# A change to a kernel

A Trainium2 kernel in raw Bass. Each change is traced through the code before it is run; then its result is given, and at the end why.

## The inputs

The reference program's inputs, by name, type and shape:

~~~text
x: float32 [64, 64, 256]
ctx_512: float32 [64, 64, 64]
L0_attn_Wq: float32 [16, 256, 16]
L0_attn_bq: float32 [16, 16]
L0_attn_Wk: float32 [4, 256, 16]
L0_attn_bk: float32 [4, 16]
L0_attn_Wv: float32 [4, 256, 16]
L0_attn_bv: float32 [4, 16]
L0_xattn_Wc: float32 [256, 256]
L0_xattn_bc: float32 [256]
L0_ffn_gate_weight: float32 [64, 256]
L0_ffn_Wg: float32 [64, 176, 256]
L0_ffn_Wu: float32 [64, 176, 256]
L0_ffn_Wd: float32 [64, 256, 176]
L0_ffn_Sg: float32 [352, 256]
L0_ffn_Su: float32 [352, 256]
L0_ffn_Sd: float32 [256, 352]
~~~

## The kernel

This version passes the check below. Parts that the changes do not touch are left out, as marked.

~~~python
import concourse.bass as bass
from concourse import mybir
from contextlib import ExitStack
F32 = mybir.dt.float32
BF16 = mybir.dt.bfloat16
I32 = mybir.dt.int32
U32 = mybir.dt.uint32
ALU = mybir.AluOpType
ACT = mybir.ActivationFunctionType
AX = mybir.AxisListType
B, S, E = 64, 64, 256
H, G, D = 16, 4, 16
NT = B * S // 128
GT = 4
NG = NT // GT
# ... lines 16 to 21 left out
FIRST, LAST = -12, 2 * NT + 10
# ... lines 23 to 35 left out
NB = NT * 128 // BT // 2
# ... lines 37 to 56 left out
class Ring:
    def __init__(self, uses):
        self.uses = uses
        self.at = {name: j for j, (name, _) in enumerate(uses)}
    def bank(self, name):
        return self.at[name] % NR
    def filled(self, name):
        return self.at[name] + 1
    def saved(self, name):
        j = self.at[name]
        who = self.uses[j][1]
        return who, sum(w == who for _, w in self.uses[:j + 1])
    def emptied(self, name):
        j = self.at[name] - NR
        return self.saved(self.uses[j][0]) if j >= 0 else None
# ... lines 72 to 76 left out
    return slice(NE * h, NE * (h + 1))
def weight_rows(g):
    h = 1 - (g - NG) // (NG // 2)
    return slice(NE * h, NE * (h + 1))
def half_blocks(g):
    i = (g - NG) % (NG // 2)
    return slice(GBL * i, GBL * (i + 1))
def half_cols(g):
    i = (g - NG) % (NG // 2)
    return slice(TOK * i, TOK * (i + 1))
def is_self(g):
    return 0 <= g < NG
def is_cross(g):
    return NG <= g < 2 * NG
def crossed(m):
    return NT <= m < 2 * NT
def routed(g):
    return NG <= g < 2 * NG
def ring_uses():
    uses = []
    for m in range(FIRST, LAST):
        if crossed(m - 2):
            uses.append((("OT", m - 2), "act"))
# ... lines 100 to 106 stand in the diff
            if is_self((m + 3) // 4):
                uses.append((("Q1", (m + 3) // 4), "act"))
            if is_cross((m + 3) // 4):
                uses.append((("XT1", (m + 3) // 4), "act"))
            if routed((m - 9) // 4):
                uses.append((("LT", (m - 9) // 4), "dve"))
            if routed((m - 13) // 4):
                uses.append((("WP", (m - 13) // 4), "dve"))
        elif m % 4 == 2:
            if is_self((m + 6) // 4):
                uses.append((("XT1", (m + 6) // 4), "act"))
            if is_self((m + 2) // 4):
                uses.append((("VT", (m + 2) // 4), "act"))
        elif m % 4 == 3:
            if 0 <= (m + 5) // 4 < 2 * NG:
                uses.append((("K", (m + 5) // 4), "act"))
            if routed((m - 7) // 4):
                uses += [(("XN0", (m - 7) // 4), "act"), (("XN1", (m - 7) // 4), "act")]
        else:
            if is_self((m + 4) // 4):
                uses.append((("Q0", (m + 4) // 4), "act"))
            if is_cross((m + 4) // 4):
                uses.append((("XT0", (m + 4) // 4), "act"))
            if routed((m - 8) // 4):
                uses.append((("LP", (m - 8) // 4), "act"))
    return uses
GE = 5
MC = [(0, 128), (128, 128), (256, MS - 256)]
AT = {2 * NT + k: (k,) for k in range(8)} | {2 * NT + 8: (8, 9)}
SAVED = 6
SOON = SAVED + 4
def attention_phase(nc, ctx, mem, w):
    def sem(name):
        return ctx.enter_context(nc.semaphore(f"a_{name}"))
    X, ident, ident_bf, mask, half_pow, zeros = (mem[k] for k in ("X", "ident", "ident_bf", "mask", "half_pow", "zeros"))
# ... lines 142 to 147 stand in the diff
                         "tmp2", "t8", "wa", "rmv", "rst", "rrstd", "rnmr"))
    s_in, s_x0, s_x, s_ctx, n_in, n_x = (w[k] for k in ("s_in", "s_x0", "s_x", "s_ctx", "n_in", "n_x"))
    s_st = sem("ln_stats")
    s_mv = sem("ln_meanvar")
    s_ve = sem("ln_vareps")
    s_pw = sem("ln_power")
    s_rs = sem("ln_rstd")
    s_xh = sem("ln_out")
# ... lines 156 to 161 stand in the diff
    s_vb = sem("values_cross")
    s_sc = sem("scores")
    s_mx = sem("score_max")
    s_sub = sem("score_shift")
    s_exp = sem("exp")
    s_pv = sem("pv")
    s_rc = sem("recip")
    s_att = sem("att")
    s_res = sem("residual")
    s_b = sem("bias_added")
    s_bq = sem("bias_scaled")
    s_zd = sem("dram_zeroed")
    s_c2 = [sem(f"ctx_groups{k}") for k in range(2)]
    s_rst = sem("route_stats")
    s_rmv = sem("route_meanvar")
    s_rve = sem("route_vareps")
    s_rpw = sem("route_power")
    s_rrs = sem("route_rstd")
    s_xn = sem("route_ln_out")
    s_row = [sem(f"rows_stored{k}") for k in range(2)]
    s_wst = [sem(f"weights_stored{k}") for k in range(2)]
    s_kept = sem("kept_scores")
    s_scaled = sem("scaled_scores")
# ... lines 185 to 199 left out
    saver = {"act": s_act, "dve": s_dve}
    ring = Ring(ring_uses())
    KDMA = 16 * H
    def bank(name):
        return banks[ring.bank(name)]
    def saved(name):
        who, count = ring.saved(name)
        return saver[who], count
    def emptied(name):
        who, count = ring.emptied(name)
        return saver[who], count
    with nc.Block() as block:
        @block.sync
        def _(sp):
            def block_keys(g):
                if is_self(g):
                    sp.wait_ge(s_k, g + 1)
                else:
                    sp.wait_ge(*saved(("K", g)))
# ... lines 219 to 229 left out
            def late_inputs():
                sp.dma_start(w["wc_sb"][:], w["wc"].rearrange("(c p) n -> p c n", p=128)).then_inc(s_ctx, 16)
# ... lines 232 to 241 left out
            rows = w["rows"][0:NT * 128, :].rearrange("(g t p) e -> g p t e", p=128, t=GT)
# ... lines 243 to 249 left out
            for g in range(1, NG):
                sp.dma_start(X[:, g * GT:(g + 1) * GT, :], x_rows[:, g * GT:(g + 1) * GT, :]).then_inc(s_x, 16)
            for g in range(2 * NG):
                if g == 1:
                    sp.wait_ge(s_clr, 1)
                if routed(g - 3):
                    store_rows(g - 3)
                if routed(g - 5):
# ... lines 258 to 261 left out
                if g == 1:
                    late_inputs()
                    sp.dma_start(w["rows"][NT * 128:, :], zeros[0:CAP, 0:E + NE]).then_inc(s_zd, 16)
                if 2 <= g <= NG + 1:
                    zero_rows(g - 2)
            for g in range(2 * NG, 2 * NG + 5):
# ... lines 268 to 272 left out
                if routed(g - 3):
                    store_rows(g - 3)
                if routed(g - 5):
# ... lines 276 to 281 left out
        def _(pe):
            def empty_bank(name):
                if ring.emptied(name):
                    pe.wait_ge(*emptied(name))
                return bank(name)
            def xt(g, v):
# ... lines 288 to 293 left out
                last.then_inc(s_fill, 1)
            def project(name, weight, g):
                out = empty_bank(name)
                pe.wait_ge(*saved(("XT1", g)))
                for c in range(2):
                    last = nc.tensor.matmul(out[:], weight(c), xhT[:, g % 2, c, :], start=c == 0, stop=c == 1)
                last.then_inc(s_fill, 1)
            def keys(g):
                if is_self(g):
                    project(("K", g), lambda c: w["wkv_sb"][:, c, :], g)
                else:
# ... lines 305 to 312 left out
                    last.then_inc(s_fill, 1)
            def queries(g, c):
                project((f"Q{c}", g), lambda e: w["wq_sb"][:, e, 128 * c:128 * (c + 1)], g)
            def values_t(g):
                out = empty_bank(("VT", g))
                pe.wait_ge(*saved(("K", g)))
# ... lines 319 to 321 left out
                last.then_inc(s_fill, 1)
            def scores(m):
                g, t = m // GT, m % GT
                cross = is_cross(g)
                if t == 0:
                    pe.wait_ge(s_kbd, KDMA * (g + 1))
                    pe.wait_ge(*saved(("XT1" if cross else "Q1", g)))
                if m >= 2:
                    pe.wait_ge(s_sub, m - 1)
                for c in range(2):
                    if not cross:
# ... lines 333 to 336 left out
                    for r, b in ((0, 0), (1, 0), (0, 1), (1, 1)):
                        rows = slice(64 * r, 64 * (r + 1))
                        at = 128 * t + 64 * b
                        last = nc.tensor.matmul(Sc[m % 2][64 * b:64 * (b + 1), r, 256 * c:256 * (c + 1)],
                                                qT[rows, g % 2, c, at:at + 64],
                                                kbd[g % 2][rows, c, 2 * t + b].rearrange("p h k -> p (h k)"),
                                                start=cross, stop=True)
                last.then_inc(s_sc, 1)
            def probs_t(m):
                pe.wait_ge(s_exp, m + 1)
                for v in range(2):
# ... lines 348 to 351 left out
                    last.then_inc(s_fill, 1)
            def pv(m):
                g, t = m // GT, m % GT
                if t == 0:
                    if is_cross(g):
                        pe.wait_ge(s_vb, 2 * (g - NG + 1))
                    else:
                        pe.wait_ge(*saved(("VT", g)))
                pe.wait_ge(*saved(("TP1", m)))
# ... lines 361 to 370 left out
            def out_t(m):
# ... lines 372 to 376 left out
                last.then_inc(s_fill, 1)
            def wc(m):
                out = empty_bank(("WC", m))
                pe.wait_ge(*saved(("OT", m)))
                for c in range(2):
                    last = nc.tensor.matmul(out[:, 0:E], oT[:, m % 2, c, :], w["wc_sb"][:, c, :],
                                            start=c == 0, stop=c == 1)
                last.then_inc(s_fill, 1)
            def xn_t(g):
                for c in range(2):
# ... lines 387 to 393 left out
                    last.then_inc(s_fill, 1)
            def logits(g):
                out = empty_bank(("LP", g))
                pe.wait_ge(*saved(("XN1", g)))
# ... lines 398 to 400 left out
                last.then_inc(s_fill, 1)
            def logits_t(g):
                out = empty_bank(("LT", g))
                pe.wait_ge(*saved(("LP", g)))
# ... lines 405 to 407 left out
                last.then_inc(s_fill, 1)
            def weights_t(g):
# ... lines 410 to 420 left out
                last.then_inc(s_fill, 1)
            def shared_up(k):
                i, u = k // 6, k % 6
                (m0, n), half = MC[u // 2], u % 2
                if k == 0:
                    pe.wait_ge(s_shw, 48)
                    pe.wait_ge(s_sub, 2 * NT)
                if u == 0:
                    pe.wait_ge(*saved(("XN1", NG + i)))
# ... lines 430 to 437 left out
            for m in range(FIRST, LAST):
                if 0 <= m - 1 < 2 * NT:
                    pv(m - 1)
                if 0 <= m + 1 < 2 * NT:
                    scores(m + 1)
                if crossed(m - 2):
                    out_t(m - 2)
                if 0 <= m < 2 * NT:
                    probs_t(m)
                if crossed(m - 2):
                    wc(m - 2)
                if m % 4 == 1:
# ... lines 450 to 455 left out
                    if routed((m - 9) // 4):
                        logits_t((m - 9) // 4)
                    if routed((m - 13) // 4):
# ... lines 459 to 464 left out
                elif m % 4 == 3:
                    if 0 <= (m + 5) // 4 < 2 * NG:
                        keys((m + 5) // 4)
                    if routed((m - 7) // 4):
                        xn_t((m - 7) // 4)
                else:
# ... lines 471 to 474 left out
                    if routed((m - 8) // 4):
# ... lines 476 to 479 left out
        def _(act):
            def normalize(g, t):
                act.wait_ge(s_rs, g + 1)
                if g >= 1:
                    act.wait_ge(s_fill, ring.filled((f"XT{t // 2}", g - 1)))
                nc.scalar.activation(xh[:, t, :], X[:, GT * (g % NG) + t, :], ACT.Identity,
                                     bias=nmr[:, g % 2, t:t + 1], scale=rstd[:, g % 2, t:t + 1]).then_inc(s_xh, 1)
            def xt(g, v):
                name = (f"XT{v}", g)
                act.wait_ge(s_fill, ring.filled(name))
                src = bank(name)[:].rearrange("p (t c q) -> p c t q", t=2, c=2)
                cols = slice(256 * v, 256 * (v + 1))
                if is_cross(g):
                    if v == 0:
                        act.wait_ge(s_sc, 4 * (g - 1))
                    nc.scalar.activation(qT[:, g % 2, :, cols].rearrange("p c (t q) -> p c t q", t=2), src,
                                         ACT.Identity, scale=SCALE).then_inc(s_act, 1)
                else:
                    nc.scalar.copy(xhT[:, g % 2, :, cols].rearrange("p c (t q) -> p c t q", t=2), src).then_inc(s_act, 1)
            def keys(g):
                name = ("K", g)
                act.wait_ge(s_fill, ring.filled(name))
                if g >= 1:
                    act.wait_ge(s_kbd, KDMA * g)
                src = bank(name)
                if is_cross(g):
                    for t in (0, 1):
                        last = nc.scalar.copy(kT[:].rearrange("p (u t q) -> p u t q", u=2, t=2)[:, :, t, :],
                                              src[64 * t:64 * (t + 1), 0:256].rearrange("p (u q) -> p u q", u=2))
                    last.then_inc(s_act, 1)
                else:
# ... lines 511 to 515 left out
                    nc.scalar.activation(vT[64:128], src.unsqueeze(2).to_broadcast([64, GB, 2, S]),
                                         ACT.Identity, bias=w["bkv_sb"][64:128, :]).then_inc(s_act, 1)
            def queries(g, c):
# ... lines 519 to 521 left out
                act.wait_ge(s_fill, ring.filled(name))
                nc.scalar.activation(qT[:, g % 2, c, :], bank(name)[:], ACT.Identity,
                                     scale=SCALE, bias=w["bqs_sb"][:, c:c + 1]).then_inc(s_act, 1)
            def values(g):
                name = ("VT", g)
                act.wait_ge(s_fill, ring.filled(name))
# ... lines 528 to 531 left out
                for h in range(2):
                    rows = slice(64 * h, 64 * (h + 1))
                    last = nc.scalar.copy(vbd[rows, g % 2, :, :, h, 0:D],
                                          bank(name)[rows, :].rearrange("p (b g d) -> p b g d", g=G, d=D))
                last.then_inc(s_act, 1)
            def out_t(m):
                name = ("OT", m)
                act.wait_ge(s_fill, ring.filled(name))
                nc.scalar.copy(oT[:, m % 2].rearrange("p c q -> p (c q)"), bank(name)[:, 0:E]).then_inc(s_act, 1)
            def probs(m):
                if m >= 2:
                    act.wait_ge(s_pv, m - 1)
                for v in range(2):
                    name = (f"TP{v}", m)
                    act.wait_ge(s_fill, ring.filled(name))
                    nc.scalar.copy(ET[:, m % 2, 4 * v:4 * v + 4].rearrange("p j q -> p (j q)"),
                                   bank(name)[:]).then_inc(s_act, 1)
            def route_norm(g):
                act.wait_ge(s_rrs, g - NG + 1)
                if g >= NG + 2:
                    act.wait_ge(s_row[g % 2], 16 * ((g - NG) // 2))
                    act.wait_ge(s_fill, ring.filled(("XN1", g - 2)))
                else:
                    act.wait_ge(s_fill, ring.filled(("Q1", g - 2 if g - 2 < NG else NG - 1)))
                for t in range(GT):
                    nc.scalar.activation(xhT[:, g % 2, t // 2, 256 * (t % 2):256 * (t % 2 + 1)],
                                         X[:, GT * (g - NG) + t, :], ACT.Identity,
                                         bias=rnmr[:, g % 2, t:t + 1], scale=rrstd[:, g % 2, t:t + 1]).then_inc(s_xn, 1)
            def xn_t(g):
                for c in range(2):
                    name = (f"XN{c}", g)
                    act.wait_ge(s_fill, ring.filled(name))
                    nc.scalar.copy(xnT[:, c, TOK * (g - NG):TOK * (g - NG + 1)], bank(name)[:]).then_inc(s_act, 1)
            def logits(g):
                name = ("LP", g)
                act.wait_ge(s_fill, ring.filled(name))
                if g >= NG + 1:
                    act.wait_ge(s_fill, ring.filled(("LT", g - 1)))
                nc.scalar.copy(logT[:], bank(name)[0:NE, :]).then_inc(s_act, 1)
            def logit_exp(g):
                act.wait_ge(*saved(("LT", g)))
                nc.scalar.activation(lg[:], lg[:], ACT.Exp).then_inc(s_ex, 1)
            def weights_t(g):
# ... lines 575 to 580 stand in the diff
            def first_keys():
                act.wait_ge(s_k, 1)
                for h in range(HH):
                    src = 16 * (2 + h // HQ)
                    act.dma_start(kbd[0][D * h:D * (h + 1), 1, :, h % HQ, :],
                                  kT[src:src + D, :].rearrange("p (b k) -> p b k", k=S)).then_inc(s_kbd, 16)
            def shared_save(k):
                n, half = MC[k // 2][1], k % 2
                act.wait_ge(s_shu, k + 1)
                nc.scalar.copy(mem["su" if half else "sg"][0:n, k // 2, :], mem["banks"][(k + 2) % 4][0:n, :]).then_inc(s_shs, 1)
            act.wait_ge(s_in, n_in)
            nc.scalar.mul(w["bqs_sb"][:], w["bq_sb"][:], SCALE).then_inc(s_bq, 1)
            act.wait_ge(s_bq, 1)
            for m in range(FIRST, LAST):
                if crossed(m - 2):
# ... lines 596 to 601 stand in the diff
                    route_norm((m - 6) // 4)
                if m % 4 == 0 and is_self((m + 8) // 4):
                    normalize((m + 8) // 4, 0)
                    normalize((m + 8) // 4, 1)
                if m % 4 == 1 and is_self((m + 7) // 4):
                    normalize((m + 7) // 4, 2)
                    normalize((m + 7) // 4, 3)
                if m % 4 == 3 and is_cross((m + 5) // 4):
                    normalize((m + 5) // 4, 0)
                    normalize((m + 5) // 4, 1)
                if m % 4 == 0 and is_cross((m + 4) // 4):
                    normalize((m + 4) // 4, 2)
                    normalize((m + 4) // 4, 3)
                if m % 4 == 1:
                    if is_self((m + 7) // 4):
                        xt((m + 7) // 4, 0)
                elif m % 4 == 2:
                    if is_self((m + 6) // 4):
                        xt((m + 6) // 4, 1)
                elif m % 4 == 3:
                    if 0 <= (m + 5) // 4 < 2 * NG:
                        keys((m + 5) // 4)
                if 0 <= m + 1 < 2 * NT:
                    exp(m + 1)
                if m % 4 == 1:
# ... lines 627 to 630 left out
                    if routed((m - 13) // 4):
# ... lines 632 to 635 left out
                elif m % 4 == 3:
                    if routed((m - 7) // 4):
                        xn_t((m - 7) // 4)
                else:
# ... lines 640 to 643 left out
                    if routed((m - 8) // 4):
# ... lines 645 to 649 left out
        def _(dve):
            def stats(g, t):
# ... lines 652 to 657 left out
                nc.vector.bn_stats(st[:, t, :], X[:, GT * (g % NG) + t, :]).then_inc(s_st, 1)
# ... lines 659 to 661 left out
                dve.wait_ge(s_st, 4 * g + t + 1)
                nc.vector.bn_aggr(mv[:, g % 2, t, :], st[:, t, :]).then_inc(s_mv, 1)
            def shift(m):
                dve.wait_ge(s_sc, m + 1)
                sc = Sc[m % 2][:].rearrange("p r (h k) -> p (r h) k", k=S)
                nc.vector.reduce_max(mx[:, m % 2, :], sc, AX.X).then_inc(s_mx, 1)
                if m >= 2:
                    dve.wait_ge(s_fill, ring.filled(("TP1", m - 2)))
                dve.wait_ge(s_mx, m + 1)
                nc.vector.tensor_tensor(E_[:, m % 2, :].rearrange("p (h k) -> p h k", k=S), sc,
                                        mx[:, m % 2, :].unsqueeze(2).to_broadcast([128, H, S]),
                                        ALU.subtract).then_inc(s_sub, 1)
            def recip(m):
                dve.wait_ge(s_pv, m + 1)
                o = O[:, 0:H * VW].rearrange("p (h v) -> p h v", v=VW)
                nc.vector.reciprocal(rc[:, m % 2, :], o[:, :, D]).then_inc(s_rc, 1)
            def output(m):
                o = O[:, 0:H * VW].rearrange("p (h v) -> p h v", v=VW)
                if crossed(m - 2):
                    dve.wait_ge(s_fill, ring.filled(("OT", m - 2)))
                elif m >= 2:
                    dve.wait_ge(s_res, m - 1)
                dve.wait_ge(s_rc, m + 1)
# ... lines 685 to 699 stand in the diff
                if n % GT == 0 and n >= 2 * GT:
                    dve.wait_ge(s_rrs, n // GT - 1)
                dve.wait_ge(s_rst, n + 1)
                nc.vector.bn_aggr(rmv[:, n // GT % 2, n % GT, :], rst[:, n % GT, :]).then_inc(s_rmv, 1)
            def logits(g):
                i, name = g - NG, ("LT", g)
                dve.wait_ge(s_fill, ring.filled(name))
                lt = bank(name)[:, 0:GT * NE].rearrange("p (t e) -> p t e", e=NE)
                nc.vector.reduce_max(m4[:], lt, AX.X).then_inc(s_m4, 1)
                dve.wait_ge(s_m4, i + 1)
                nc.vector.tensor_tensor(lg[:], lt, m4[:].unsqueeze(2).to_broadcast([128, GT, NE]),
                                        ALU.subtract).then_inc(s_dve, 1)
            def groups(g):
                i = g - NG
                dve.wait_ge(s_ex, i + 1)
                if i >= 1:
                    dve.wait_ge(s_scaled, i)
                nc.vector.reduce_sum(r4[:], lg[:], AX.X).then_inc(s_sm, 1)
                nc.vector.reduce_max(gs[:], lg[:].rearrange("p t (g e) -> p (t g) e", e=NE // NGRP),
                                     AX.X).then_inc(s_sm, 1)
                dve.wait_ge(s_sm, 3 * i + 1)
                nc.vector.reciprocal(r4[:], r4[:]).then_inc(s_sm, 1)
                dve.wait_ge(s_sm, 3 * i + 3)
# ... lines 723 to 734 left out
            def experts(g):
# ... lines 736 to 740 left out
                nc.vector.memset(t8[:, :, TOPK:8], -1.0).then_inc(s_t8, 1)
                dve.wait_ge(s_t8, 5 * i + 5)
                for t in range(GT):
                    nc.vector.match_replace(tmp2[:, t, :], t8[:, t, :], tmp[:, t, :], -1.0).then_inc(s_te, 1)
                dve.wait_ge(s_te, 5 * i + 4)
                if i >= 2:
                    dve.wait_ge(s_fill, ring.filled(("WP", g - 2)))
                    dve.wait_ge(s_wst[g % 2], 16 * (i // 2))
                nc.vector.tensor_scalar(wa[:, g % 2, :, key_rows(g)], tmp2[:], 0.0, None, ALU.is_lt).then_inc(s_te, 1)
            def keys(g):
                i, packed = g - NG, bank(("WP", g))[NE:128, 0:GBL]
                blk = mem["keys"][key_rows(g), half_blocks(g)]
                dve.wait_ge(s_packed, i + 1)
                nc.vector.scalar_tensor_tensor(out=blk, in0=packed, scalar=0.0, in1=desc[key_rows(g), half_blocks(g)],
                                               op0=ALU.is_gt, op1=ALU.mult).then_inc(s_blk, 1)
                dve.wait_ge(s_blk, i + 1)
                if i < NG - 1:
                    dve.wait_ge(s_wk, i + 1)
                nc.vector.tensor_tensor(blk, blk, packed, ALU.add).then_inc(s_dve, 1)
            for m in range(FIRST, LAST):
                if 0 <= m - 1 < 2 * NT:
                    recip(m - 1)
# ... lines 763 to 787 stand in the diff
                    groups_kept((m - 11) // 4)
                if m % 4 == 0 and routed((m - 12) // 4):
                    experts((m - 12) // 4)
        @block.gpsimd
        def _(pool):
            def deviation(g):
                pool.wait_ge(s_mv, 4 * (g + 1))
                if g >= 2:
                    pool.wait_ge(s_xh, 4 * (g - 1))
                nc.gpsimd.tensor_scalar(rstd[:, g % 2, :], mv[:, g % 2, :, 1], EPS, None, ALU.add).then_inc(s_ve, 1)
                pool.wait_ge(s_ve, g + 1)
                nc.gpsimd.tensor_tensor(rstd[:, g % 2, :], rstd[:, g % 2, :], half_pow[:, 0:GT],
                                        ALU.pow).then_inc(s_pw, 1)
                pool.wait_ge(s_pw, 2 * g + 1)
                nc.gpsimd.tensor_tensor(nmr[:, g % 2, :], mv[:, g % 2, :, 0], rstd[:, g % 2, :],
                                        ALU.mult).then_inc(s_pw, 1)
                pool.wait_ge(s_pw, 2 * g + 2)
                nc.gpsimd.tensor_scalar(nmr[:, g % 2, :], nmr[:, g % 2, :], -1.0, None, ALU.mult).then_inc(s_rs, 1)
            def route_deviation(g):
                i, k = g - NG, g % 2
                pool.wait_ge(s_rmv, 4 * (i + 1))
                if i >= 2:
                    pool.wait_ge(s_xn, 4 * (i - 1))
                nc.gpsimd.tensor_scalar(rrstd[:, k, :], rmv[:, k, :, 1], EPS, None, ALU.add).then_inc(s_rve, 1)
                pool.wait_ge(s_rve, i + 1)
                nc.gpsimd.tensor_tensor(rrstd[:, k, :], rrstd[:, k, :], half_pow[:, 0:GT], ALU.pow).then_inc(s_rpw, 1)
                pool.wait_ge(s_rpw, 2 * i + 1)
                nc.gpsimd.tensor_tensor(rnmr[:, k, :], rmv[:, k, :, 0], rrstd[:, k, :], ALU.mult).then_inc(s_rpw, 1)
                pool.wait_ge(s_rpw, 2 * i + 2)
                nc.gpsimd.tensor_scalar(rnmr[:, k, :], rnmr[:, k, :], -1.0, None, ALU.mult).then_inc(s_rrs, 1)
# ... lines 818 to 820 left out
                nc.gpsimd.tensor_tensor(tmp[:].rearrange("p t (g e) -> p (t g) e", e=NE // NGRP),
                                        lg[:].rearrange("p t (g e) -> p (t g) e", e=NE // NGRP),
                                        gm[:].unsqueeze(2).to_broadcast([128, GT * NGRP, NE // NGRP]),
                                        ALU.mult).then_inc(s_kept, 1)
                pool.wait_ge(s_kept, i + 1)
                nc.gpsimd.tensor_tensor(sc[:], tmp[:], r4[:].unsqueeze(2).to_broadcast([128, GT, NE]),
                                        ALU.mult).then_inc(s_scaled, 1)
            def weigh(g):
                i = g - NG
                pool.wait_ge(s_scaled, i + 1)
                pool.wait_ge(s_te, 5 * (i + 1))
                if i >= 2:
                    pool.wait_ge(s_wst[g % 2], 16 * (i // 2))
                nc.gpsimd.tensor_tensor(wa[:, g % 2, :, weight_rows(g)], sc[:], wa[:, g % 2, :, key_rows(g)],
                                        ALU.mult).then_inc(s_wa, 1)
            def residual(m):
                pool.wait_ge(s_att, m + 1)
                nc.gpsimd.tensor_tensor(X[:, m, :], X[:, m, :], att[:, m % 2, :], ALU.add).then_inc(s_res, 1)
            def bias(g):
                i = g - NG
                if i == 0:
                    pool.wait_ge(s_ctx, 16 * 3)
                pool.wait_ge(s_xh, 4 * g + 4)
# ... lines 844 to 849 stand in the diff
                pool.wait_ge(s_pv, 4 * (g - 1))
                for h in range(2):
                    nc.gpsimd.tensor_scalar(vbd[:, g % 2, :, :, h, 0:D],
                                            w["ctx2"][:, i % 2].rearrange("p b (g d) -> p b g d", d=D),
                                            mem["halfmask"][:, h:h + 1], None, ALU.mult).then_inc(s_vb, 1)
            nc.gpsimd.memset(kbd[1][:], 0.0).then_inc(s_clr, 1)
            pool.wait_ge(s_clr, 1)
            nc.gpsimd.memset(vbd[:], 0.0).then_inc(s_clr, 1)
            pool.wait_ge(s_clr, 2)
            for h in range(2):
                nc.gpsimd.tensor_scalar(vbd[:, :, :, :, h, D], vbd[:, :, :, :, h, D], mem["halfmask"][:, h:h + 1], None,
                                        ALU.add).then_inc(s_clr, 1)
            def pack_matrix():
                nc.gpsimd.memset(pack[:], 0.0).then_inc(s_pk, 1)
                for i in range(BT):
                    pool.wait_ge(s_pk, i + 1)
                    nc.gpsimd.affine_select(out=pack[:], in_=pack[:], compare_op=ALU.not_equal,
                                            fill=float(2 ** (BT - 1 - i)), base=-i, pattern=[[-BT, 128 // BT]],
                                            channel_multiplier=1).then_inc(s_pk, 1)
            for m in range(FIRST, LAST):
                if m == 8:
                    pack_matrix()
                if m % 4 == 3 and is_self((m + 9) // 4):
                    deviation((m + 9) // 4)
                if m % 4 == 2 and is_cross((m + 6) // 4):
# ... lines 875 to 882 stand in the diff
                    keep((m - 11) // 4)
                if m % 4 == 0 and routed((m - 12) // 4):
# ... lines 885 to 890 stand in the diff
        out += [("U", g, u) for u in range(6)] + [("D", g, t) for t in range(GT)]
    return out
def moe_phase(nc, ctx, mem, w):
    def sem(name):
        return ctx.enter_context(nc.semaphore(f"m_{name}"))
    X, ident, xnT, key, wt, kw, nz, tk, outs, top1, low, left, cand, off, bits, top2, both, thr, top, tokf, slot, mark, lastk, sg, su, hT, sh, tokens, targets = (
        mem[k] for k in ("X", "ident", "xnT", "keys", "wt", "kw", "nz", "tk", "outs", "top1", "low", "left", "cand", "off", "bits", "top2", "both", "thr", "top", "tokf", "slot",
                         "mark", "lastk", "sg", "su", "hT", "sh", "tokens", "targets"))
    xg, xT, sil, hid, wcol, own, lastone, lastrow = (
        mem[k] for k in ("xg", "xT", "sil", "hid", "wcol", "own", "lastone", "lastrow"))
    lastsb = mem["lastsb"]
    P = mem["banks"]
    sgu, sd, wgu, wd = mem["sgu"], mem["sd"], w["wgu_sb"], w["wd_sb"]
    s_w = w["s_w"]
    y0 = xnT[:].rearrange("p c n -> p (c n)").rearrange("p (g t e) -> p g t e", t=GT, e=E)
    wgu_words = wgu[:].rearrange("p j n -> p (j n)")
    y1 = [wgu_words[:, GT * E * g:GT * E * (g + 1)] for g in range(5)]
    y1 += [tk[:, GT * E * g:GT * E * (g + 1)] for g in range(2)]
    y1 = [y.rearrange("p (t e) -> p t e", e=E) for y in y1] + [sh]
    sums = [y[0:NT * 128, :].rearrange("(g t p) e -> g p t e", p=128, t=GT) for y in w["sums"]]
    out_rows = w["out"].rearrange("(g t p) e -> g p t e", p=128, t=GT)
    XP, GP, DP = P[0:2], P[2:4], P[4:6]
    LATE = late_pieces()
# ... lines 914 to 975 left out
    with nc.Block() as block:
# ... lines 977 to 1111 left out
        def _(act):
            def gate(g):
                for c, (m0, m) in enumerate(MC):
# ... lines 1115 to 1123 left out
                    nc.scalar.copy(su[0:m, c, :], P[2 * c + 1][0:m, :]).then_inc(s_sil, 1)
            def save_down(g):
                for b in range(2):
# ... lines 1127 to 1129 left out
                    nc.scalar.copy(sh[:, 2 * b:2 * b + 2, :].rearrange("p t e -> p (t e)"), P[6 + b][:]).then_inc(s_sh, 1)
# ... lines 1131 to 1140 left out
            def save(e):
# ... lines 1142 to 1144 left out
                nc.scalar.copy(xT[:, e % 2].rearrange("p c s -> p (c s)"), XP[e % 2][:, 0:2 * CAP]).then_inc(s_xe, 1)
# ... lines 1146 to 1164 left out
            for g in range(NG):
                act.wait_ge(s_res, g + 1)
                act.dma_start(out_rows[g], X[:, GT * g:GT * (g + 1), :]).then_inc(s_out, 16)
            act.wait_ge(s_out, 16 * NG)
        @block.gpsimd
        def _(pool):
# ... lines 1171 to 1176 left out
            def add(g):
                pool.wait_ge(s_sh, 2 * (g + 1))
                nc.gpsimd.tensor_tensor(X[:, GT * g:GT * (g + 1), :], X[:, GT * g:GT * (g + 1), :], sh[:],
                                        ALU.add).then_inc(s_add, 1)
            def last_token():
# ... lines 1182 to 1186 left out
                nc.gpsimd.tensor_scalar(base, v, -(UNIT - 1) / 2, ROUND, ALU.add, ALU.add).then_inc(s_bit, 1)
                pool.wait_ge(s_bit, 1)
                nc.gpsimd.tensor_scalar(base, base, -ROUND, None, ALU.add).then_inc(s_bit, 1)
# ... lines 1190 to 1205 left out
                nc.gpsimd.tensor_tensor(off[rows, :], off[rows, :], bits[rows, :], ALU.add).then_inc(s_bit, 1)
# ... lines 1207 to 1213 left out
            def scatter(e):
# ... lines 1215 to 1217 left out
                pool.indirect_dma_start(w["sums"][e % 2],
                                        bass.IndirectOffsetOnAxis(ap=targets[:, e:e + 1], axis=0),
                                        outs[:, e % EB, :], None, compute_op=ALU.add).then_inc(s_s[e % 2], 16)
# ... lines 1221 to 1228 left out
            for m, fill in ((own, 0.0), (lastone, 1.0), (lastrow, float(NT * 128 + CAP - 1))):
# ... lines 1230 to 1234 left out
            nc.gpsimd.tensor_tensor(nz[:], nz[:], key[:], ALU.add).then_inc(s_nz, 1)
            hidden(1)
            last_token()
            nc.gpsimd.iota(tk[:], pattern=[[-UNIT, NT * 64]], base=NT * 128 * UNIT, channel_multiplier=0,
                           allow_small_or_imprecise_dtypes=True).then_inc(s_tk, 1)
            add(0)
            hidden(2)
            add(1)
            for g in range(3, GE):
                hidden(g)
                add(g - 1)
# ... lines 1246 to 1248 left out
            add(GE - 1)
# ... lines 1250 to 1257 left out
            for g in range(NG):
                pool.wait_ge(s_y[g], 32)
                nc.gpsimd.tensor_tensor(y0[:, g], y0[:, g], y1[g], ALU.add).then_inc(s_sum, 1)
        @block.vector
        def _(dve):
            def late_drain(k):
# ... lines 1264 to 1270 left out
                elif kind == "D":
                    x = X[:, GT * g + n, :]
                    dve.wait_ge(s_late, k + 1)
                    nc.vector.tensor_tensor(x, out[:, 0:E], x, ALU.add).then_inc(s_ladd, 1)
            def weights(e):
                j = e % EB
                dve.wait_ge(s_g[j], 16 * (e // EB + 1))
                nc.vector.tensor_scalar(wcol[:, j:j + 1], xg[:, j, E + e:E + e + 1], own[:], lastone[:],
                                        ALU.mult, ALU.add).then_inc(s_wc, 1)
# ... lines 1280 to 1304 left out
            nc.vector.tensor_reduce(lastk[:, 3:4], nz[:], AX.X, ALU.min).then_inc(s_min, 1)
            dve.wait_ge(s_top1, rounds)
            nc.vector.tensor_scalar(low[:], top1[:], -(UNIT - 1) / 2, ROUND, ALU.add, ALU.add).then_inc(s_unp, 1)
            dve.wait_ge(s_unp, 1)
            nc.vector.tensor_scalar(low[:], low[:], -ROUND, None, ALU.add).then_inc(s_unp, 1)
# ... lines 1310 to 1316 left out
            for i in range(BT):
# ... lines 1318 to 1321 left out
                nc.vector.scalar_tensor_tensor(out=left[:], in0=cand[:, i, :], scalar=-bit, in1=left[:],
                                               op0=ALU.mult, op1=ALU.add).then_inc(s_unp, 1)
# ... lines 1324 to 1346 left out
            nc.vector.tensor_scalar(thr[0:NE, :], top[NE:128, CAP - 2:CAP - 1], float(UNIT * NT * 64), None,
                                    ALU.add).then_inc(s_thr, 1)
            dve.wait_ge(s_bit, 8 + 2 * BT)
            nc.vector.tensor_reduce(lastk[NE:128, 2:3], off[NE:128, :], AX.X, ALU.max).then_inc(s_tok, 1)
            nc.vector.tensor_scalar(mark[NE:128, :], top[NE:128, :], 0.0, None, ALU.is_equal).then_inc(s_tok, 1)
            dve.wait_ge(s_tok, 1)
            nc.vector.tensor_scalar(lastk[NE:128, 5:6], lastk[NE:128, 2:3], float(-UNIT * NT * 128),
# ... lines 1354 to 1358 left out
            nc.vector.tensor_tensor(lastk[NE:128, 2:3], lastk[NE:128, 2:3], lastk[NE:128, 5:6],
                                    ALU.add).then_inc(s_tok, 1)
            dve.wait_ge(s_tok, 4)
            nc.vector.scalar_tensor_tensor(out=mark[NE:128, :], in0=top[NE:128, :], scalar=-1.0,
                                           in1=mark[NE:128, :], op0=ALU.mult, op1=ALU.add).then_inc(s_tok, 1)
            dve.wait_ge(s_tok, 6)
            nc.vector.tensor_scalar(tokf[NE:128, 0:CAP - 1], mark[NE:128, 0:CAP - 1], 1.0 / UNIT, float(NT * 128),
                                    ALU.mult, ALU.add)
            nc.vector.tensor_scalar(tokf[NE:128, CAP - 1:CAP], lastk[NE:128, 2:3], 1.0 / UNIT, float(NT * 128),
                                    ALU.mult, ALU.add).then_inc(s_tok, 1)
# ... lines 1369 to 1371 left out
            nc.vector.tensor_scalar(targets[:], P[0][0:CAP, 0:NE], own[:], lastrow[:], ALU.mult,
                                    ALU.add).then_inc(s_list, 1)
# ... lines 1374 to 1388 left out
            def overflow(b):
                dve.wait_ge(s_ov, b + 1)
                xt = X[:, 2 * b:2 * b + 2, :]
                nc.vector.tensor_tensor(xt, P[b % 8][:].rearrange("p (t e) -> p t e", e=E), xt, ALU.add).then_inc(s_xo, 1)
# ... lines 1393 to 1396 left out
            for g in range(NG):
                dve.wait_ge(s_sum, g + 1)
                dve.wait_ge(s_xo, 2 * g + 2)
                x = X[:, GT * g:GT * (g + 1), :]
                nc.vector.tensor_tensor(x, x, y0[:, g], ALU.add).then_inc(s_res, 1)
def decoder_layer(nc, x, ctx_rows, wq, bq, wk, bk, wv, bv, wc, bc, gate, sgu, sd, wgu, wd, out):
    ctx = ExitStack()
    with ctx:
        def sb(name, shape, dt=F32):
            return stack[-1].enter_context(nc.sbuf_tensor(name, shape, dt))
# ... lines 1407 to 1409 left out
        rows_d = nc.dram_tensor("rows_d", (NT * 128 + CAP, E + NE), F32, kind="Internal").ap()
        sums_d = [nc.dram_tensor(f"sum{k}_d", (NT * 128 + CAP, E), F32, kind="Internal").ap() for k in range(2)]
        lasts_d = nc.dram_tensor("lasts_d", (NE, E), F32, kind="Internal").ap()
        mem = {}
        mem["X"] = sb("X", [128, NT, E])
# ... lines 1415 to 1419 left out
        w = dict(gate=gate, x=x, ctx=ctx_rows, wq=wq, bq=bq, wk=wk, bk=bk, wv=wv, bv=bv, wc=wc, bc=bc, rows=rows_d,
                 sums=sums_d, lasts=lasts_d, wgu=wgu, wd=wd, sgu=sgu, sd=sd, out=out)
        mem["keys"] = sb("keys", [128, NB])
        mem["wt"] = sb("wt", [128, NT * 64])
        early = ExitStack()
        stack.append(early)
        mem["xnT"] = sb("xnT", [128, 2, NT * 128])
# ... lines 1427 to 1434 left out
        mem["ring"] = [pb(f"ring{k}", [128, 512]) for k in range(NR)]
        mem["banks"] = [mem["Sc"][k // 2][:, k % 2] for k in range(4)] + [mem["O"][:]] + [r[:] for r in mem["ring"]]
        attn = ExitStack()
        stack.append(attn)
        for name, shape in (("gate", [128, 2, NE]), ("desc", [128, NB]), ("pack", [128, 128 // BT]), ("logT", [NE, TOK]), ("lg", [128, GT, NE]),
                            ("m4", [128, GT]), ("r4", [128, GT]), ("sc", [128, GT, NE]), ("gs", [128, GT * NGRP]),
                            ("gs2", [128, GT * NGRP]), ("g8", [128, GT, 8]), ("gm", [128, GT * NGRP]),
                            ("tmp", [128, GT, NE]), ("tmp2", [128, GT, NE]), ("t8", [128, GT, 8]),
                            ("wa", [128, 2, GT, 2 * NE]), ("rmv", [128, 2, GT, 2]), ("rst", [128, GT, 6]),
                            ("rrstd", [128, 2, GT]), ("rnmr", [128, 2, GT])):
            mem[name] = sb(name, shape)
        mem["zeros"] = zeros = sb("zeros", [128, E + NE])
        mem["ident_bf"] = sb("ident_bf", [128, 128], BF16)
        mem["mask"] = sb("mask", [128, HQ * S], BF16)
        mem["halfmask"] = sb("halfmask", [128, 2])
        mem["amv"] = sb("amv", [128, 2, GT, 2])
        mem["ast"] = sb("ast", [128, GT, 6])
        mem["arstd"] = sb("arstd", [128, 2, GT])
        mem["nmr"] = sb("nmr", [128, 2, GT])
        mem["xh"] = sb("xh", [128, GT, E])
        mem["xhT"] = sb("xhT", [128, 2, 2, TOK])
        mem["qT"] = sb("qT", [128, 2, 2, TOK])
        mem["kT"] = sb("kT", [64, TOK])
        mem["vT"] = sb("vT", [128, GB, 2, S])
        mem["vbd"] = sb("vbd", [128, 2, GB, G, 2, VW])
        mem["ET"] = sb("ET", [128, 2, H // 2, 128])
        mem["E"] = sb("E", [128, 2, H * S])
        mem["mx"] = sb("mx", [128, 2, H])
# ... lines 1463 to 1468 stand in the diff
        w["bq_sb"] = sb("bq_sb", [128, 2])
        w["bqs_sb"] = sb("bqs_sb", [128, 2])
        w["bkv_sb"] = sb("bkv_sb", [128, 1])
        w["bc_sb"] = sb("bc_sb", [128, E])
        w["ctxA"] = sb("ctxA", [128, 2, GT, G * D])
        w["ctx2"] = sb("ctx2", [128, 2, GB, G * D])
        s_const = ctx.enter_context(nc.semaphore("constants"))
        s_zero = ctx.enter_context(nc.semaphore("const_fill"))
        s_vconst = ctx.enter_context(nc.semaphore("constants_dve"))
        w["s_in"] = ctx.enter_context(nc.semaphore("inputs"))
        w["s_x0"] = ctx.enter_context(nc.semaphore("x_first"))
        w["s_x"] = ctx.enter_context(nc.semaphore("x_rest"))
        w["s_ctx"] = ctx.enter_context(nc.semaphore("ctx"))
        w["n_in"], w["n_x"] = 16 * 6, 16 * (NG - 1)
        with nc.Block() as block:
            @block.gpsimd
            def _(pool):
                for n, (m, value) in enumerate(((mem["ident"], 0.0), (mem["mask"], 0.0))):
                    nc.gpsimd.memset(m[:], value).then_inc(s_zero, 1)
                pool.wait_ge(s_zero, 2)
                nc.gpsimd.affine_select(out=mem["ident"][:], in_=mem["ident"][:], compare_op=ALU.not_equal, fill=1.0,
                                        base=0, pattern=[[-1, 128]], channel_multiplier=1).then_inc(s_const, 1)
# ... lines 1491 to 1498 left out
                for h in range(2):
                    pool.wait_ge(s_const, 4 + h)
                    nc.gpsimd.iota(mem["desc"][NE * h:NE * (h + 1), :], pattern=[[-BT * UNIT, NB]],
                                   base=(NT * 128 - BT * NB * h) * UNIT, channel_multiplier=0,
# ... lines 1503 to 1513 left out
            def _(sp):
                x_rows = x.rearrange("(n p) e -> p n e", p=128)
                sp.dma_start(mem["X"][:, 0:GT, :], x_rows[:, 0:GT, :]).then_inc(w["s_x0"], 16)
# ... lines 1517 to 1531 left out
        stack.append(moe)
        for name, shape in (("kw", [128, NB]), ("nz", [128, NB]), ("tk", [128, NT * 64]), ("outs", [CAP, EB, E]), ("top1", [128, CAP]),
# ... lines 1534 to 1543 left out
def kernel(**inputs):
# ... lines 1545 to 1551 left out
    arrays = {
# ... lines 1553 to 1560 left out
        "wc": a["xattn_Wc"].T,
# ... lines 1562 to 1577 left out
~~~

## The check

Each version is built for the chip and then run in the instruction-level simulator with its race detector on. The run must end, and the outputs must be finite and agree with the reference within bounds. A version can fail by a data race, a semaphore race, a deadlock, NaN or inf, wrong values, a read of memory that it has not written, or a refusal by the build. The simulator fills memory that was never written with NaN and refuses most reads of bytes that still belong to an earlier tile.

## Change 1, to the kernel above

~~~diff
--- before.py
+++ after.py
@@ -100,7 +100,7 @@
         if 0 <= m < 2 * NT:
             uses += [(("TP0", m), "act"), (("TP1", m), "act")]
         if crossed(m - 2):
-            uses.append((("WC", m - 2), "dve"))
+            uses.append((("WC", m - 2), "act"))
         if m % 4 == 1:
             if is_self((m + 7) // 4):
                 uses.append((("XT0", (m + 7) // 4), "act"))
@@ -142,6 +142,7 @@
     xh, xhT, qT, kT, kbd, vT, vbd, ET, E_, mx, mv, st, rstd, nmr, rc, att, oT = (
         mem[k] for k in ("xh", "xhT", "qT", "kT", "kbd", "vT", "vbd", "ET", "E", "mx", "amv", "ast", "arstd", "nmr",
                          "rc", "att", "oT"))
+    wcs = mem["wcs"]
     Sc, O, banks = mem["Sc"], mem["O"], mem["ring"]
     xnT, gate, desc, pack, logT, lg, m4, r4, sc, gs, gs2, g8, gm, tmp, tmp2, t8, wa, rmv, rst, rrstd, rnmr = (
         mem[k] for k in ("xnT", "gate", "desc", "pack", "logT", "lg", "m4", "r4", "sc", "gs", "gs2", "g8", "gm", "tmp",
@@ -156,6 +157,7 @@
     s_fill = sem("ring_filled")
     s_act = sem("ring_act")
     s_dve = sem("ring_dve")
+    s_cross = sem("cross_added")
     s_k = sem("keys_saved")
     s_kbd = sem("keys_blocked")
     s_clr = sem("cleared")
@@ -575,6 +577,12 @@
                 name = ("WP", g)
                 act.wait_ge(s_fill, ring.filled(name))
                 nc.scalar.copy(mem["wt"][weight_rows(g), half_cols(g)], bank(name)[0:NE, :]).then_inc(s_wk, 1)
+            def cross(m):
+                name = ("WC", m)
+                act.wait_ge(s_fill, ring.filled(name))
+                if m - NT >= 2:
+                    act.wait_ge(s_cross, m - NT - 1)
+                nc.scalar.copy(wcs[:, m % 2, :], bank(name)[:, 0:E]).then_inc(s_act, 1)
             def exp(m):
                 act.wait_ge(s_sub, m + 1)
                 nc.scalar.activation(E_[:, m % 2, :], E_[:, m % 2, :], ACT.Exp).then_inc(s_exp, 1)
@@ -596,6 +604,8 @@
                     out_t(m - 2)
                 if 0 <= m < 2 * NT:
                     probs(m)
+                if crossed(m - 2):
+                    cross(m - 2)
                 if m % 4 == 2 and routed((m - 10) // 4):
                     logit_exp((m - 10) // 4)
                 if m % 4 == 2 and routed((m - 6) // 4):
@@ -685,15 +695,9 @@
                 nc.vector.tensor_tensor(att[:, m % 2, :].rearrange("p (h d) -> p h d", d=D), o[:, :, 0:D],
                                         rc[:, m % 2, :].unsqueeze(2).to_broadcast([128, H, D]),
                                         ALU.mult).then_inc(s_att, 1)
-            def wc(m):
-                name = ("WC", m)
-                dve.wait_ge(s_fill, ring.filled(name))
-                if m % GT == 0:
-                    dve.wait_ge(s_b, m // GT - NG + 1)
-                nc.vector.tensor_tensor(X[:, m - NT, :], bank(name)[:, 0:E], X[:, m - NT, :], ALU.add).then_inc(s_dve, 1)
             def route_stats(m):
                 n = m - NT
-                dve.wait_ge(s_dve, ring.saved(("WC", m))[1])
+                dve.wait_ge(s_cross, n + 1)
                 nc.vector.bn_stats(rst[:, n % GT, :], X[:, n, :]).then_inc(s_rst, 1)
             def route_meanvar(m):
                 n = m - NT
@@ -763,25 +767,23 @@
                     output(m - 1)
                 if 0 <= m + 1 < 2 * NT:
                     shift(m + 1)
+                if crossed(m - 3):
+                    route_stats(m - 3)
                 gp, gx, t = (m + 12) // 4, (m + 9) // 4, m % 4
                 if is_self(gp):
                     stats(gp, t)
                 if is_cross(gx):
                     stats(gx, (m + 1) % 4)
-                if crossed(m - 2):
-                    wc(m - 2)
                 if is_self(gp):
                     meanvar(gp, t)
                 if is_cross(gx):
                     meanvar(gx, (m + 1) % 4)
-                if crossed(m - 2):
-                    route_stats(m - 2)
                 if m % 4 == 1 and routed((m - 9) // 4):
                     logits((m - 9) // 4)
                 if m % 4 == 1 and routed((m - 13) // 4):
                     keys((m - 13) // 4)
-                if crossed(m - 2):
-                    route_meanvar(m - 2)
+                if crossed(m - 3):
+                    route_meanvar(m - 3)
                 if m % 4 == 2 and routed((m - 10) // 4):
                     groups((m - 10) // 4)
                 if m % 4 == 3 and routed((m - 11) // 4):
@@ -844,6 +846,12 @@
                 nc.gpsimd.tensor_tensor(X[:, GT * i:GT * (i + 1), :], X[:, GT * i:GT * (i + 1), :],
                                         w["bc_sb"][:].unsqueeze(1).to_broadcast([128, GT, E]),
                                         ALU.add).then_inc(s_b, 1)
+            def cross(m):
+                if m % GT == 0:
+                    pool.wait_ge(s_b, m // GT - NG + 1)
+                pool.wait_ge(*saved(("WC", m)))
+                nc.gpsimd.tensor_tensor(X[:, m - NT, :], wcs[:, m % 2, :], X[:, m - NT, :],
+                                        ALU.add).then_inc(s_cross, 1)
             def values(g):
                 i = g - NG
                 pool.wait_ge(s_c2[i % 2], 48 * (i // 2 + 1))
@@ -875,8 +883,8 @@
                     deviation((m + 6) // 4)
                 if m % 4 == 1 and is_cross((m + 3) // 4):
                     bias((m + 3) // 4)
-                if m % 4 == 1 and routed((m - 5) // 4):
-                    route_deviation((m - 5) // 4)
+                if m % 4 == 2 and routed((m - 6) // 4):
+                    route_deviation((m - 6) // 4)
                 if m % 4 == 2 and is_cross((m + 2) // 4):
                     values((m + 2) // 4)
                 if m % 4 == 3 and routed((m - 11) // 4):
@@ -885,6 +893,8 @@
                     weigh((m - 12) // 4)
                 if 0 <= m - 1 < NT:
                     residual(m - 1)
+                if crossed(m - 2):
+                    cross(m - 2)
 def late_pieces():
     out = []
     for g in range(GE, NG):
@@ -1463,6 +1473,7 @@
         mem["rc"] = sb("rc", [128, 2, H])
         mem["att"] = sb("att", [128, 2, E])
         mem["oT"] = sb("oT", [128, 2, 2, 128])
+        mem["wcs"] = sb("wcs", [128, 2, E])
         w["wq_sb"] = sb("wq_sb", [128, 2, E])
         w["wkv_sb"] = sb("wkv_sb", [128, 2, 2 * G * D])
         w["wc_sb"] = sb("wc_sb", [128, 2, E])
~~~

### Trace

1. The hunks, in order.
- `ring_uses`: the `("WC", m - 2)` use changes saver from "dve" to "act".
- New name `wcs = mem["wcs"]`; new semaphore `s_cross`.
- ACT gains `cross(m)`: it copies the WC bank to `wcs[:, m % 2, :]` and increments `s_act`. It is called after `probs(m)`.
- DVE loses `wc(m)`. `route_stats` waits on `s_cross` instead of `s_dve`. `route_stats` and `route_meanvar` move to `m - 3`, the former to just after `shift`.
- Pool gains `cross(m)`, which adds `wcs` into X and is called last in the iteration. `route_deviation` moves from m % 4 == 1 to m % 4 == 2, with `(m - 6) // 4`.
- SBUF gains `wcs` [128, 2, 256] fp32, 2048 bytes per partition.

2. Saver counts. `saved` counts the uses of one saver in list order, so ACT must increment `s_act` in that order. The list for one m is OT(m-2), TP0(m), TP1(m), WC(m-2), then the m % 4 uses. ACT runs `out_t(m - 2)`, `probs(m)`, `cross(m - 2)`, then `xt`, `keys` and the rest. For m = NT+2 the order is OT(NT), TP0, TP1, WC(NT), which matches. At m = 2NT, 2NT+1 the TP uses vanish on both sides. `cross` increments once per use. DVE now increments `s_dve` only in `logits` and `keys`, in the list's LT, WP order.

3. Banks. `mem["banks"]` has 4 + 1 + NR entries and indices up to 7 are used, so NR appears to be 3. Could PE wait for a bank whose WC is emptied only after a later fill? ACT empties WC before it needs any later ring fill. Its waits are the WC fill and `s_cross`; the fill needs OT saved, which ACT did earlier in the same iteration, and WC's own bank, which use j - 3 (that same OT while TP0 and TP1 exist) has freed. No loop arises through the ring.

4. `wcs` reuse. With n = m - NT, ACT waits `s_cross >= n - 1` for n >= 2. For n = 2 that is 1, so add 0 has finished reading slot 0; for n = 31 it is 30, so adds 0 to 29 are done, and slot 1 was read by add 29. Pool increments `s_cross` once per tile on its completion. Since NT = 32 is even, `m % 2` equals `n % 2` on both sides. Pool reads after `pool.wait_ge(*saved(("WC", m)))`, and ACT's increment sits on the copy itself. The first read of each slot therefore follows a full write of 256 columns.

5. Operands. Pool has no access to PSUM; its add takes `wcs` and X, both in SBUF, all fp32. ACT reads PSUM and writes SBUF, also legal.

6. Removed block: `wc` carried the WC fill wait, now in ACT's `cross`, and the `s_b` wait at m % GT == 0, now in Pool's. For m = NT the value is 1; `bias(NG)` runs on Pool at loop NT - 3 and `cross(NT)` at NT + 2. The wait makes that same-engine dependency explicit, so the independence of the Q7 cores does not matter. For tiles 1 to 3 of a group the same earlier wait on Pool still holds. `bias` keeps `pool.wait_ge(s_xh, 4 * g + 4)`, so the normalizing reads precede any change of X.

7. Readers of the changed X. `route_stats` waits `s_cross >= n + 1`, so its own tile is added. `route_norm` on ACT waits `s_rrs`, which follows `s_rmv >= 4(i + 1)`, which follows the four stats and hence the four adds. X is ordered for both.

8. `rst` slots. Does losing the self-wait on `s_dve` let `bn_stats(n)` overwrite a slot that `bn_aggr(n - 4)` still reads? Take n = 4i. Pool's `cross` for it runs at loop NT+4i+2, after `route_deviation` of group i - 1 in that very iteration, which waited `s_rmv >= 4i`. So `s_cross >= 4i + 1` implies the aggregate of tile 4i - 1 and those before it. The slot is free. `route_meanvar` still waits `s_rst >= n + 1` for the read of `rst`.

9. `rmv` slots: at n % 4 == 0 and n >= 8, DVE waits `s_rrs >= n // 4 - 1`. For n = 8 it is 1, met by Pool at loop NT+6, whereas DVE is at NT+11.

10. Does `route_deviation` deadlock? For i = 0 it is at Pool loop NT+6 and waits `s_rmv >= 4`. DVE does `route_meanvar(NT+3)` at loop NT+6, after `route_stats(NT+3)`, which needs `s_cross >= 4` from Pool loop NT+5, already past. Before it DVE needs pv(NT+5) and scores(NT+7), which PE issues first in its loop NT+6 and which need ACT's loop NT+5 work and DVE's earlier loops. ACT's `route_norm` waits in loop NT+6, after `cross(NT+4)`; that copy needs `s_cross >= 3` from Pool loop NT+4. The next exp comes after `route_norm` but nothing named above needs it. At the end, i = 7 is at 2NT+2, within LAST - 1 = 2NT+9.

11. Other Pool work ahead of `cross`. `deviation` at m % 4 == 2 needs DVE's meanvar of the same m, and DVE now first meets `route_stats(m - 3)`, which needs only Pool loop m - 1. `values` waits `s_pv >= 4(g - 1)`, PE loop 4g - 4, while Pool is at 4g - 2. `weigh` needs `experts` of DVE loop m; DVE's `route_stats` there again needs only Pool loop m - 1. ACT's `cross` looks back to Pool loop m - 2. Every new edge goes backward, or forward within an iteration without returning. The start of `keep` and the SP stores are partly left out.

12. DVE's `keys` at m % 4 == 1 waits `s_wk` from ACT's `weights_t` of the same m, behind ACT's `cross(m - 2)`. That copy needs Pool loop m - 2, which does not need DVE loop m. This closes too.

13. Semaphore ownership: only Pool increments `s_cross`, only ACT `s_act`, and neither is cleared in the printed lines.

14. Space: growth is 2 KiB per partition. The total cannot be formed because several allocations, `kbd` among them, are left out; this leaves a residual risk of a build refusal.

15. Weighing. No fault was found in the order of ring savers, slots, X or waits. The riskiest new access is ACT's write of `wcs[:, m % 2, :]` beside Pool's read, closed by `act.wait_ge(s_cross, m - NT - 1)`; next is `rst` reuse, closed through `s_cross`. The forecast is that the version will pass, with unseen space and left-out waits as the remaining doubt.

Verdict before the run: it passes the check (chance of passing: 85 in 100).

### Result

The version passed the check.

## Why change 1 passed

A near version deadlocked:

~~~text
DeadlockException: Deadlock detected!
simulate(): machine quiescent with 15 timeline(s) still parked — deadlock:
  Core 0: DVE waits for PL, PL waits for DVE.
  Core 0: DVE is stuck at I-5939 (BNStats, kernel.py:701): a_cross_added (Sem116) is 3 and must be >= 4. PL I-6940 (TensorTensor, kernel.py:853) would add 1, but comes 4 instructions after I-6932, where PL is stuck; 28 more instructions would ad
~~~

From that version to this one:

~~~diff
--- before.py
+++ after.py
@@ -884,6 +884,6 @@
                 if m % 4 == 1 and is_cross((m + 3) // 4):
                     bias((m + 3) // 4)
-                if m % 4 == 1 and routed((m - 5) // 4):
-                    route_deviation((m - 5) // 4)
+                if m % 4 == 2 and routed((m - 6) // 4):
+                    route_deviation((m - 6) // 4)
                 if m % 4 == 2 and is_cross((m + 2) // 4):
                     values((m + 2) // 4)
~~~

The place most likely to break was the order of `route_deviation` and `cross` on Pool. `route_deviation` for group i waits for `s_rmv` 4(i + 1). DVE gives that only after `route_stats` of tile 4i + 3, and this now needs `s_cross` 4i + 4, an increment that Pool itself makes in `cross(NT + 4i + 3)` at loop NT + 4i + 5. The line `if m % 4 == 2 and routed((m - 6) // 4):` puts the wait at loop NT + 4i + 6, one iteration after that add.

The near version had `if m % 4 == 1 and routed((m - 5) // 4):`, which runs at loop NT + 5 for i = 0, ahead of `cross(m - 2)` at the end of that iteration. Its message shows exactly this: DVE in BNStats with `a_cross_added` at 3 and 4 needed, and the Pool add that would supply it 4 instructions after I-6932, where Pool is stuck. Four fits I-6932 being the first of the four instructions of `route_deviation`, though the message does not name that one, so this is likely. The rule comes from the code and the message: an in-order engine cannot wait for a result that depends on its own later instruction. The old order was safe because DVE did the WC add itself.

The trace in hindsight. The forecast was right. Step 10 decided it: Pool's wait for `s_rmv` 4 stands at loop NT + 6, and the fourth add at loop NT + 5. It did not try the old place at m % 4 == 1, which the near version shows to be fatal. Step 8 used the same placement to order `rst` reuse.



The result settles, for the simulator and build, the space doubt of step 14 and the left-out parts of `keep` and the SP stores in step 11. Step 3 inferred NR = 3 from the bank indices; its definition is left out. Step 12 rested on `weights_t` being called in the same iteration, and those call lines are left out too. Nothing was run on a chip.

To carry over. When work moves to another engine's queue, find every wait already on that queue that depends on the moved result through other engines, and check by loop number that each comes after the instruction that produces it.
